# A change to a kernel

A Trainium2 kernel in raw Bass. Each change is traced through the code before it is run; then its result is given, and at the end why.

## The inputs

From the reference program:

~~~python
kernel_name = 'mk_xattn_ffn_d1_seqx_r8_fb1ef3'
~~~

The reference program's inputs, by name, type and shape:

~~~text
x: float32 [16, 128, 128]
ctx_1024: float32 [16, 128, 128]
mask_BxS2_if1: int32 [16, 128]
L0_xattn_Wq: float32 [128, 128]
L0_xattn_Wk: float32 [128, 128]
L0_xattn_Wv: float32 [128, 128]
L0_xattn_Wo: float32 [128, 128]
L0_ffn_wg: float32 [8, 128]
L0_ffn_w1: float32 [8, 256, 128]
L0_ffn_w3: float32 [8, 256, 128]
L0_ffn_w2: float32 [8, 128, 256]
~~~

## The kernel

This version passes the check below. Parts that the changes do not touch are left out, as marked.

~~~python
from contextlib import ExitStack
import numpy as np
import concourse.bass as bass
from concourse import mybir
F32 = mybir.dt.float32
F32R = mybir.dt.float32r
I32 = mybir.dt.int32
ALU = mybir.AluOpType
ACT = mybir.ActivationFunctionType
X = mybir.AxisListType.X
P = 128
B, S, D = 16, 128, 128
H, HD = 16, 8
NG, NJ = 4, 4
R = 32
QB = 4
NQ = B // QB
T = QB * S
E, I = 8, 256
NB = E * I // P
SCALE = float(HD) ** -0.5
NEG = -1.0e9 / SCALE
EPS = 1e-5
SH = 3
CT = 128
PHASES = (3, NQ - 3)
CAPS = [n * T for n in PHASES]
NTS = [(2 * c - E) // CT + E for c in CAPS]
NT = sum(NTS)
NC = CAPS[0] // CT
REGS = [c + CT for c in CAPS]
RW = D + 1
PAIRS = 2 * B * S
IN_RANGE = "counts are at most the capacity of a region, and the table ends in a minimum with the last row or expert"
XR, GR, YR = 15, 3, 14
def split_constant(v):
    bits = np.float32(v).view(np.uint32)
    hi = np.uint32(bits & np.uint32(0xFFFFF000)).view(np.float32)
    return float(hi), float(np.float32(np.float32(v) - hi))
C_ID, C_CQ, C_CK, C_ONE, C_HEAD, C_BATCH, C_LOW, C_BIAS = 0, 128, 129, 130, 132, 148, 152, 216
C_TRI, C_ALL, C_BASE, C_FULL, C_UPTO, C_IDS, C_TILE = 344, 472, 600, 616, 632, 696, 696 + 2 * B
C_N = C_TILE + NTS[0]
C_PAD, C_END = C_N, C_N + RW
def constants():
    c = np.zeros((P, C_END), np.float32)
    p = np.arange(P)
    r = p % R
    c[:, C_ID:C_ID + P] = np.eye(P)
    c[:, C_CQ] = np.where((r >= 16) & (r < 24), -1.0, np.where((r == 24) | (r == 25), 1.0, 0.0))
    c[:, C_CK] = np.where((r >= 8) & (r < 16), -1.0, 0.0)
    c[:, C_ONE] = (r == 24) | (r == 25)
    for h in range(H):
        c[:, C_HEAD + h] = p % H == h
    for b in range(QB):
        c[:, C_BATCH + b] = (p // H) % QB == b
    for e in range(E):
        c[:, C_LOW + E * e:C_LOW + E * e + e] = 1.0
    c[:, C_TRI:C_TRI + P] = p[:, None] < p[None, :]
    c[:, C_ALL:C_ALL + P] = 1.0
    c[:, C_FULL:C_FULL + NC] = CT * np.arange(NC)
    for e in range(E):
        for k in range(2):
            c[:, C_BASE + E * k + e] = REGS[k] * e
        c[:, C_UPTO + E * e:C_UPTO + E * e + e + 1] = 1.0
    for b in range(B):
        for k in range(2):
            first = 0 if b < QB * PHASES[0] else QB * PHASES[0]
            c[:, C_IDS + 2 * b + k] = k * CAPS[b // QB // PHASES[0]] + (b - first) * S + p
    c[:, C_TILE:C_TILE + NTS[0]] = np.arange(NTS[0])
    c[:, C_PAD + D] = np.int32(PAIRS).view(np.float32)
    hi, lo = split_constant(NEG)
    for j in range(NJ):
        c[0, C_BIAS + R * j + 24] = hi
        c[0, C_BIAS + R * j + 25] = lo
    return c
WORK_BANKS, STACK_BANKS = (6, 7), (0, 1, 6, 7)
EARLY_FILLS = {4: [("x2T", 0)], 6: [("lg", 0)], 10: [("rk", 0)], 12: [("x2T", 1)], 14: [("lg", 1)], 18: [("rk", 1)]}
LAST_FILLS = {2: [("x2T", 2)], 4: [("lg", 2)], 7: [("rk", 2)], 8: [("cn", 0)]}
WEIGHT_STEPS = {0: [0, 1], 2: [2, 3], 3: [4], 4: [5], 8: [6], 9: [7], 12: [8], 14: [9], 16: [10], 17: [11]}
END_FILLS = [("x2T", NQ - 1), ("lg", NQ - 1), ("rk", NQ - 1), ("cn", 1)]
def last_fills(tick):
    return LAST_FILLS.get(tick, [])
def slot_order():
    order = [("xT", 0)]
    for u in range(NQ):
        order += [("V", u)]
        if u:
            order += [("MT", u - 1)]
        order += [("st", u, k) for k in range(2 * NG)]
        order += [("xT", u + 1)] if u + 1 < NQ else [name for tick in EARLY_FILLS for name in EARLY_FILLS[tick]]
    order += [("MT", NQ - 1)]
    for tick in range(-1, NG * (QB + 1)):
        order += last_fills(tick)
    order += END_FILLS
    slot, bank_of, turn, used = {}, {}, {}, {}
    alternate = 0
    for n, name in enumerate(order):
        if name[0] == "st":
            bank = STACK_BANKS[name[-1] % 4]
            alternate = 0
        elif name in END_FILLS:
            bank = WORK_BANKS[1]
        else:
            bank = WORK_BANKS[alternate % 2]
            alternate += 1
        slot[name], bank_of[name], turn[name] = n, bank, used.get(bank, 0)
        used[bank] = used.get(bank, 0) + 1
    return slot, bank_of, turn, used
STACKS = [(0, 0), (1, 0), (1, 1), (1, 2), (1, 3), (0, 1), (0, 2), (0, 3)]
NS = len(STACKS)
def program(nc, x, ctx_in, mask, Wq, Wk, Wv, Wo, wg, w1, w3, w2, consts, xg, ys, out):
    slot, bank_of, turn, uses = slot_order()
    with ExitStack() as stack:
        def sb(name, shape, dt=F32):
            return stack.enter_context(nc.sbuf_tensor(name, shape, dt))
        def sem(name):
            return stack.enter_context(nc.semaphore(name))
# ... lines 118 to 134 left out
        which = sb("which", [P, QB, 2, E])
# ... lines 136 to 155 left out
        cT = sb("cT", [P, T])
        ck = sb("ck", [P, T])
        st_hi = sb("st_hi", [P, SH, T], F32R)
        st = sb("st", [P, 2, 2, NG, T], F32R)
        bd = sb("bd", [P, 6, NG * NJ * P], F32R)
        m_neg = sb("m_neg", [P, QB * H])
        m_hi = sb("m_hi", [P, QB * H], F32R)
        m_hl = sb("m_hl", [P, 2, QB * H])
        mT = sb("mT", [P, P])
        m_bd = sb("m_bd", [P, H, P], F32R)
        unused = sb("unused", [P, 1])
        big = sb("big", [P, 4, 2048])
        oT = w_nat[:, :, :].rearrange("p (k a) d -> p k (a d)", k=2)
        rz = sb("rz", [P, H])
        on = sb("on", [P, P])
        onT = sb("onT", [P, P])
        lg = sb("lg", [P, QB, E])
        lsum = sb("lsum", [P, QB])
        sel = sb("sel", [P, QB, E])
        dif = sb("dif", [P, QB, E])
        rank = sb("rank", [P, QB, E])
        th = sb("th", [P, QB, E])
        ew = sb("ew", [P, QB, E])
        raw13 = sb("raw13", [P, 2, NB * P])
        prob = [big[:, k, :].rearrange("p (h q) -> p h q", h=H) for k in range(2)]
        va = [big[:, 2 + k, 0:QB * H * R].rearrange("p (m r) -> p m r", r=R) for k in range(2)]
        def bd_slot(k, n):
            return bd[:, 3 * (1 - k) + n % 3, :].rearrange("p (g j q) -> p g j q", g=NG, j=NJ)
        wt = bd[:, :, :].rearrange("p w (k c) -> p w k c", k=NB)
        w3_lo = st[:, 0, 1, :, :].rearrange("p g (m c) -> p (g m) c", c=P)
        wt_hi = [wt[:, 0], wt[:, 2], wt[:, 4]]
        wt_lo = [wt[:, 1], w3_lo, wt[:, 5]]
        raw = [raw13[:, 0, :], raw13[:, 1, :], ctx_all[:, :, :].rearrange("p b d -> p (b d)")]
        def sent_rows(q):
            if q == 2:
                return st_hi[:, :, :].bitcast(F32).rearrange("p s t -> p (s t)")[:, 0:2 * QB * RW].rearrange("p (b k c) -> p b k c", b=QB, k=2)
            return rows2[:, q % 3, :, :, :]
        x2s = [cT, ck]
        def routing_scratch(q):
            gt, eq = (x2s[q % 2][:, k * QB * E * E:(k + 1) * QB * E * E].rearrange("p (b e f) -> p b e f", b=QB, e=E) for k in range(2))
            return gt, eq
        line = m_hl[:, :, :].rearrange("p a m -> p (a m)")
        got = raw13[:, :, :].rearrange("p k (b d) -> p k b d", b=B)
        o_sb = ctx_all
        ctxT = ctx_all[:, :, :].rearrange("p (u b) d -> p u (b d)", u=NQ)
        flat = st[:, :, :, :, :].rearrange("p a b g t -> p (a b g) t")
        g_hi = [flat[:, 8 + k, 0:I] for k in range(GR)]
        g_lo = [flat[:, 11 + k, 0:I] for k in range(GR)]
        t_hi = [flat[:, 14, k * CT:(k + 1) * CT] for k in range(2)]
        t_lo = [flat[:, 15, k * CT:(k + 1) * CT] for k in range(2)]
        space = big[:, :, :].rearrange("p a t -> p (a t)")
        sil = [space[:, k * I:(k + 1) * I] for k in range(2)]
        gg = [space[:, (2 + k) * I:(3 + k) * I] for k in range(2)]
        y_sb = [space[:, 2048 + k * D:2048 + (k + 1) * D] for k in range(YR)]
        acc = [space[:, 4 * I + k * D:4 * I + (k + 1) * D] for k in range(2)]
        xt = [space[:, 4096 + k * RW:4096 + (k + 1) * RW] for k in range(XR)]
        bank = [stack.enter_context(nc.psum_tensor(f"bank{k}", [P, 512], F32)) for k in range(8)]
        def work_bank(name):
            return bank[bank_of[name]]
        s1 = bank[0:4]
        s2 = [bank[2], bank[3]]
        ob = [bank[4], bank[5]]
        def s1_ring(u):
            return 2 if u else 4
        hb = [bank[0], bank[1]]
        tb = [bank[2][:, 0:CT], bank[6][:, 0:CT]]
        gb = [bank[3], bank[4]]
        yb = bank[5]
        in_c, in_w, in_wv, in_wo, in_wg, in_w13, in_w2 = (sem(n) for n in ("in_c", "in_w", "in_wv", "in_wo", "in_wg", "in_w13", "in_w2"))
        in_x = [sem(f"in_x{k}") for k in range(NQ)]
        in_ctx = [sem(f"in_ctx{k}") for k in range(NQ)]
        in_last = [sem(f"in_last{k}") for k in range(2)]
        in_mask = [sem(f"in_mask{k}") for k in range(NQ)]
        out_done = sem("out_done")
        sel_ready = sem("sel_ready")
        rows_ready, wgt_ready = sem("rows_ready"), sem("wgt_ready")
        sent = [[sem(f"sent{q}_{k}") for k in range(2)] for q in range(NQ)]
        tab_ready = sem("tab_ready")
        pad_ready = sem("pad_ready")
        padded = [sem(f"padded{k}") for k in range(2)]
        in_t = [sem(f"in_t{k}") for k in range(XR)]
        t_full, thi_ready, tlo_ready = sem("t_full"), sem("thi_ready"), sem("tlo_ready")
        ysb_out = [sem(f"ysb_out{k}") for k in range(YR)]
        in_g = [sem(f"in_g{k}") for k in range(NQ)]
        o_ready = sem("o_ready")
        work_full = sem("work_full")
        work_taken = {k: sem(f"work_taken{k}") for k in STACK_BANKS}
        dve_done = sem("dve_done")
        pool_done = sem("pool_done")
        ws_cleared, ws_ready = sem("ws_cleared"), sem("ws_ready")
        va_cleared = sem("va_cleared")
        setup_ready = sem("setup_ready")
        mask_ready = sem("mask_ready")
        var_ready = sem("var_ready")
        rstd_ready = sem("rstd_ready")
        xn_ready = sem("xn_ready")
        xhi_ready = sem("xhi_ready")
        ck_ready = sem("ck_ready")
        ckhi_ready, cklo_ready = sem("ckhi_ready"), sem("cklo_ready")
        sthi_ready = sem("sthi_ready")
        bd_cleared = sem("bd_cleared")
        kbd_ready = [sem(f"kbd_ready{k}") for k in range(3)]
        qbd_ready = [sem(f"qbd_ready{k}") for k in range(3)]
        s1_full, max_done = sem("s1_full"), sem("max_done")
        mhl_ready = sem("mhl_ready")
        mbd_ready = sem("mbd_ready")
        s2_full, prob_ready = sem("s2_full"), sem("prob_ready")
        o_full, oT_ready = sem("o_full"), sem("oT_ready")
        oq_full, on_ready = sem("oq_full"), sem("on_ready")
        on_full, onT_ready = sem("on_full"), sem("onT_ready")
        y_full, x2_done = sem("y_full"), sem("x2_done")
        whi_ready, wlo_ready = sem("whi_ready"), sem("wlo_ready")
        dif_ready, th_ready = sem("dif_ready"), sem("th_ready")
        h_full, gT_full = sem("h_full"), sem("gT_full")
        sil_ready, gg_ready = sem("sil_ready"), sem("gg_ready")
        ghi_ready, glo_ready = sem("ghi_ready"), sem("glo_ready")
        down_done = sem("down_done")
        ysb_ready = sem("ysb_ready")
        def into_sbuf(name):
            return work_taken[bank_of[name]]
        def taken(engine, name):
            engine.wait_ge(into_sbuf(name), turn[name] + 1)
        def stacks_in(engine, u, is_k):
            for k, (kind, _) in enumerate(STACKS):
                if kind == is_k:
                    taken(engine, ("st", u, k))
        def diagonal_in(engine, k, n):
            engine.wait_ge((kbd_ready if k else qbd_ready)[n % 3], 16 * NJ * (n // 3 + 1))
        x_d = x.rearrange("(u b) s d -> u s b d", b=QB)
        out_d = out.rearrange("(u b) s d -> u s b d", b=QB)
        mask_d = mask.rearrange("(u b) s -> u (b s)", b=QB)
        def stack_columns(ws):
            heads = ws[:, :, :, :].rearrange("p k g (j r) -> p (k g j) r", j=NJ)
            return heads[:, :, 0:3 * HD].rearrange("p h (t d) -> p h t d", t=3)
        def three_times(w):
            return w.rearrange("p k (h d) -> p (k h) d", d=HD).unsqueeze(2).to_broadcast([P, 2 * H, 3, HD])
        block = stack.enter_context(nc.Block())
        @block.sync
        def _(sp):
            def load(u):
                sp.dma_start(x_all[:, QB * u:QB * (u + 1), :], x_d[u]).then_inc(in_x[u], 16)
                sp.dma_start(ctxT[:, u, :], ctx_in[u]).then_inc(in_ctx[u], 16)
            sp.dma_start(x_all[:, 0:QB, :], x_d[0]).then_inc(in_x[0], 16)
            for k, w in enumerate((Wq, Wk)):
                sp.dma_start(w_nat[:, k, :], w).then_inc(in_w, 16)
            sp.dma_start(wvT[:, :], Wv).then_inc(in_wv, 16)
            sp.wait_ge(in_ctx[0], 16)
            for u in range(1, NQ):
                load(u)
            for k, w in enumerate((w1, w3)):
                sp.dma_start(raw[k], w).then_inc(in_w13, 16)
            def block_diagonal(k, n):
                u, b = divmod(n, QB)
                stacks_in(sp, u, k)
                if n >= 3:
                    sp.wait_ge(s1_full if k else s2_full, NG * (n - 2))
                else:
                    sp.wait_ge(bd_cleared, 3 if k else 6)
                for j in range(NJ):
                    rows = slice(R * j, R * (j + 1))
                    sp.dma_start(bd_slot(k, n)[rows, :, j, :].bitcast(F32), st[rows, u % 2, k, :, b * S:(b + 1) * S].bitcast(F32)
                                 ).then_inc((kbd_ready if k else qbd_ready)[n % 3], 16)
            for u in range(NQ + 1):
                if u == NQ:
                    sp.wait_ge(work_full, slot["V", NQ - 1] + 1)
                    sp.wait_ge(ck_ready, NQ)
                    sp.dma_start(raw[2], w2).then_inc(in_w2, 16)
                for k, b in ((1, 0), (1, 1), (1, 2), (0, 3), (1, 3)):
                    if k and u < NQ:
                        block_diagonal(1, QB * u + b)
                    if not k and u >= 1:
                        block_diagonal(0, QB * (u - 1) + b)
                if u < NQ:
                    block_diagonal(0, QB * u)
                    block_diagonal(0, QB * u + 1)
                    block_diagonal(0, QB * u + 2)
            def open_phase(f):
                sp.wait_ge(pad_ready, f + 1)
                sp.dma_start(xg[f][E * REGS[f]:E * REGS[f] + CT, :], consts[:, C_PAD:C_PAD + RW]).then_inc(padded[f], 16)
                _, at = nc.values_load_multi_w_load_instructions(pad[0:1, f, :], [mybir.EngineType.SP], min_val=0, max_val=E * REGS[f] - CT,
                                                                 skip_runtime_bounds_check_because=IN_RANGE)
                for row in at:
                    sp.dma_start(xg[f][bass.ds(row, CT), :], consts[:, C_PAD:C_PAD + RW]).then_inc(padded[f], 16)
                sp.wait_ge(tab_ready, f + 1)
                _, at = nc.values_load_multi_w_load_instructions(tab[0:1, 0, 32 * f:32 * f + NTS[f]], [mybir.EngineType.SP],
                                                                 min_val=0, max_val=E * REGS[f], skip_runtime_bounds_check_because=IN_RANGE)
                for q in (range(3) if f == 0 else range(3, NQ)):
                    for k in range(2):
                        sp.wait_ge(sent[q][k], 16 * QB)
                sp.wait_ge(padded[f], 16 * (E + 1))
                return list(at)
            rows = open_phase(0)
            sp.wait_ge(o_full, 3 * QB)
            for n in range(NT):
                f = int(n >= NTS[0])
                if n == NTS[0]:
                    rows += open_phase(1)
                if n >= XR:
                    sp.wait_ge(t_full, n - XR + 1)
                    sp.wait_ge(ysb_out[(n - XR) % YR], 16 * ((n - XR) // YR + 1))
                sp.dma_start(xt[n % XR], xg[f][bass.ds(rows[n], CT), :]).then_inc(in_t[n % XR], 16)
            def results_back(f):
                for k in range(YR):
                    sp.wait_ge(ysb_out[k], 16 * ((sum(NTS[0:f + 1]) - 1 - k) // YR + 1))
            results_back(0)
            for q in range(3):
                for k in range(2):
                    start = k * CAPS[0] + q * T
                    sp.dma_start(got[:, k, QB * q:QB * (q + 1), :],
                                 ys[0][start:start + T, :].rearrange("(b p) d -> p b d", p=P)).then_inc(in_g[q], 16)
            results_back(1)
            for half in range(2):
                for k in range(2):
                    b = QB * (NQ - 1) + half * QB // 2
                    start = k * CAPS[1] + half * T // 2
                    sp.dma_start(got[:, k, b:b + QB // 2, :],
                                 ys[1][start:start + T // 2, :].rearrange("(b p) d -> p b d", p=P)).then_inc(in_last[half], 16)
            for q in range(NQ - 1):
                sp.wait_ge(o_ready, q + 1)
                sp.dma_start(out_d[q], o_sb[:, QB * q:QB * (q + 1), :]).then_inc(out_done, 16)
            for half in range(2):
                b = half * QB // 2
                sp.wait_ge(o_ready, NQ + half)
                sp.dma_start(out_d[NQ - 1][:, b:b + QB // 2, :], o_sb[:, QB * (NQ - 1) + b:QB * (NQ - 1) + b + QB // 2, :]).then_inc(out_done, 16)
            sp.wait_ge(out_done, 16 * (NQ + 1))
        @block.tensor
        def _(pe):
            def claim(name):
                if turn[name]:
                    pe.wait_ge(into_sbuf(name), turn[name])
                return work_bank(name)
            def split_product(o, w_parts, m_parts, extra=None):
                pairs = [(w_parts[0], m_parts[0]), (w_parts[0], m_parts[1]), (w_parts[1], m_parts[0])]
                if extra is not None:
                    pairs.append(extra)
                for k, (w, m) in enumerate(pairs):
                    last = nc.tensor.matmul(o, w, m, start=(k == 0), stop=(k == len(pairs) - 1))
                return last
            def transpose4(name, pieces):
                o = claim(name)
                for k, piece in enumerate(pieces):
                    last = nc.tensor.transpose(o[0:piece.shape[1], P * k:P * k + piece.shape[0]], piece,
                                               ident[0:piece.shape[0], 0:piece.shape[0]])
                last.then_inc(work_full, 1)
            pe.wait_ge(in_c, 16)
            def heads_by_query(n):
                pe.wait_ge(oT_ready, n + 1)
                for half in range(2):
                    last = nc.tensor.transpose(ob[n % 2][:, (2 + half) * P:(3 + half) * P], oT[:, n % 2, half * P:(half + 1) * P], ident)
                last.then_inc(oq_full, 1)
            def heads_by_dim(n):
                pe.wait_ge(on_ready, n + 1)
                nc.tensor.transpose(ob[n % 2][:, 0:P], on[:, :], ident).then_inc(on_full, 1)
            def project_out(n):
                pe.wait_ge(onT_ready, n + 1)
                if n == 0:
                    pe.wait_ge(in_wo, 16)
                nc.tensor.matmul(ob[n % 2][:, P:2 * P], onT[:, :], wo_s[:, :], start=True, stop=True).then_inc(y_full, 1)
            def fill(name):
                kind, q = name
                if kind == "x2T":
                    pe.wait_ge(xn_ready, QB * (NQ + q + 1))
                    transpose4(name, [sent_rows(q)[:, b, 0, 0:D] for b in range(QB)])
                if kind == "lg":
                    o = claim(name)
# ... lines 421 to 426 left out
                if kind == "rk":
                    o = claim(name)
                    pe.wait_ge(sel_ready, q + 1)
                    nc.tensor.matmul(o[:, 0:QB * E], cst[:, C_TRI:C_TRI + P], sel[:, :, :].rearrange("p b e -> p (b e)"),
                                     start=True, stop=False)
                    nc.tensor.matmul(o[:, 0:QB * E], cst[:, C_ALL:C_ALL + P], cum[:, QB * q + q // 3:QB * (q + 1) + q // 3, :].rearrange("p b e -> p (b e)"),
                                     start=False, stop=True).then_inc(work_full, 1)
                if kind == "cn":
                    o = claim(name)
                    nc.tensor.matmul(o[:, 0:E], cst[:, C_ALL:C_ALL + P], cum[:, QB * 3 if q == 0 else B + 1, :], start=True, stop=True).then_inc(work_full, 1)
            def transpose_tokens(u):
                pe.wait_ge(xn_ready, QB * (u + 1))
                transpose4(("xT", u), [xn[:, b, :] for b in range(QB)])
            def transpose_maxima(u):
                pe.wait_ge(mhl_ready, u + 1)
                transpose4(("MT", u), [m_hl[:, :, :].rearrange("p a m -> p (a m)")])
# ... lines 443 to 499 left out
            for u in range(NQ + 1):
                front(u)
                for b in range(QB + 1):
                    for g in range(NG):
                        if u >= 1 and b < QB:
# ... lines 505 to 512 left out
                            nc.tensor.matmul(s2[k % 2][:, :], ones_b[:, b, :],
                                             m_bd[:, NJ * g:NJ * (g + 1), :].rearrange("p h q -> p (h q)"),
                                             start=True, stop=False)
                            nc.tensor.matmul(s2[k % 2][:, :], st[:, (u - 1) % 2, 1, g, b * S:(b + 1) * S],
                                             bd_slot(0, n)[:, g, :, :].rearrange("p j q -> p (j q)"),
                                             start=False, stop=True).then_inc(s2_full, 1)
                        if u < NQ and b >= 1:
                            n = QB * u + b - 1
# ... lines 521 to 543 left out
            def turn_tile(n):
                pe.wait_ge(in_t[n % XR], 16 * (n // XR + 1))
                if n >= 2:
                    pe.wait_ge(tlo_ready, n - 1)
                nc.tensor.transpose(tb[n % 2], xt[n % XR][:, 0:D], ident).then_inc(t_full, 1)
# ... lines 549 to 551 left out
            def hidden(n):
                pe.wait_ge(tlo_ready, n + 1)
                if n >= 2:
                    pe.wait_ge(gg_ready, n - 1)
                h = hb[n % 2]
                both = h[:, :].rearrange("p (k i) -> p k i", k=2)
                nc.tensor.matmul(both, t_lo[n % 2], first_high[:, :, bass.ds(col[n], I)], start=True, stop=False)
                nc.tensor.matmul(both, t_hi[n % 2], first_high[:, :, bass.ds(col[n], I)], start=False, stop=False)
                for k in range(2):
                    last = nc.tensor.matmul(h[:, k * I:(k + 1) * I], t_hi[n % 2], first_low[k][:, bass.ds(col[n], I)],
                                            start=False, stop=(k == 1))
                last.then_inc(h_full, 1)
            def turn_hidden(n):
                pe.wait_ge(gg_ready, n + 1)
                if n >= 2:
                    pe.wait_ge(glo_ready, n - 1)
                for c in range(2):
                    last = nc.tensor.transpose(gb[n % 2][:, c * P:(c + 1) * P], gg[n % 2][:, c * P:(c + 1) * P], ident)
                last.then_inc(gT_full, 1)
            def down(n):
                pe.wait_ge(glo_ready, n + 1)
                if n == 0:
                    pe.wait_ge(x2_done, B)
                else:
                    pe.wait_ge(ysb_ready, n)
                o = yb[:, 0:2 * D].rearrange("p (k d) -> p k d", k=2)
                for c in range(2):
                    w = second[:, :, bass.ds(col[n] + c * P, D)]
                    nc.tensor.matmul(o, g_hi[n % GR][:, c * P:(c + 1) * P], w, start=(c == 0), stop=False)
                    last = nc.tensor.matmul(o, g_lo[n % GR][:, c * P:(c + 1) * P], w, start=False, stop=(c == 1))
                last.then_inc(down_done, 1)
            pe.wait_ge(wlo_ready, 3 * NB // 4)
            for k in (0, 1, 6):
                pe.wait_ge(work_taken[k], uses[k])
            def columns(f):
                pe.wait_ge(tab_ready, f + 1)
                _, at = nc.values_load_multi_w_load_instructions(tab[0:1, 1, 32 * f:32 * f + NTS[f]], [mybir.EngineType.PE],
                                                                 min_val=0, max_val=(E - 1) * I, skip_runtime_bounds_check_because=IN_RANGE)
                return list(at)
# ... lines 591 to 615 left out
            def copy(o, i):
                return nc.scalar.activation(o, i, ACT.Copy)
            def full(name):
                act.wait_ge(work_full, slot[name] + 1)
# ... lines 620 to 623 left out
            def clear_diagonal(k):
                act.wait_ge(in_c, 16)
                nc.scalar.activation(bd[:, k, :], cst[:, C_ID:C_ID + 1].to_broadcast([P, NG * NJ * P]), ACT.Copy, scale=0.0
                                     ).then_inc(bd_cleared, 1)
# ... lines 628 to 632 left out
            def take_heads(n):
                act.wait_ge(o_full, n + 1)
                if n >= 2:
                    act.wait_ge(oq_full, n - 1)
                copy(oT[:, n % 2, :], ob[n % 2][:, 0:2 * P]).then_inc(oT_ready, 1)
            def take_normalised(n):
                act.wait_ge(on_full, n + 1)
                if n:
                    act.wait_ge(y_full, n)
                copy(onT[:, :], ob[n % 2][:, 0:P]).then_inc(onT_ready, 1)
            def take_weights(k):
                if k == 0:
                    act.wait_ge(in_w13, 32)
                    act.wait_ge(s1_full, NG * B)
                if k == NB // 2:
                    act.wait_ge(in_w2, 16)
                    act.wait_ge(s2_full, NG * (B - 2))
                copy(wt_hi[k // 4][:, 4 * (k % 4):4 * (k % 4) + 4, :].rearrange("p k c -> p (k c)"),
                     raw[k // 4][:, 512 * (k % 4):512 * (k % 4 + 1)]).then_inc(whi_ready, 1)
            def prepare(q):
                full(("x2T", q))
                if q >= 2:
                    act.wait_ge(work_full, slot["lg", q - 2] + 1)
                    act.wait_ge(rows_ready, q - 1)
                copy(x2s[q % 2][:, :], work_bank(("x2T", q))[:, :]).then_inc(into_sbuf(("x2T", q)), 1)
            def squash(q):
                act.wait_ge(dif_ready, q + 1)
                nc.scalar.activation(th[:, :, :], dif[:, :, :], ACT.Tanh, scale=0.5).then_inc(th_ready, 1)
            def next_tokens(u, step):
                if step == 1 and u < NQ:
                    full(("xT", u))
                    copy(x_hi[:, :], work_bank(("xT", u))[:, :]).then_inc(xhi_ready, 1)
                if step == 3 and u < NQ:
                    act.wait_ge(ck_ready, u + 1)
                    copy(ck_hi[:, :], ck[:, :]).then_inc(ckhi_ready, 1)
# ... lines 668 to 717 left out
                            if (b, g) in ((1, 1), (3, 1)):
                                prepare(b // 2)
                            if (b, g) in ((2, 2), (4, 3)):
                                squash(b // 3)
                        if b < QB:
                            n = QB * (u - 1) + b
                            k = NG * n + g
                            act.wait_ge(s2_full, k + 1)
                            if g == 0 and n >= 2:
                                act.wait_ge(o_full, n - 1)
                            nc.scalar.activation(prob[n % 2][:, NJ * g:NJ * (g + 1), :].rearrange("p h q -> p (h q)"),
                                                 s2[k % 2][:, :], ACT.Exp, scale=SCALE).then_inc(prob_ready, 1)
                        if u == NQ:
                            for k in WEIGHT_STEPS.get(NG * b + g, []):
                                take_weights(k)
                if u == 0:
                    for k in (3, 4, 5):
                        clear_diagonal(k)
                    for g in range(NG):
                        next_tokens(1, g)
            take_heads(B - 1)
            nc.scalar.activation(unused[:, :], cst[:, C_ONE:C_ONE + 1], ACT.Silu)
            def round_tile(n):
                act.wait_ge(t_full, n + 1)
                if n >= 2:
                    act.wait_ge(h_full, n - 1)
                copy(t_hi[n % 2], tb[n % 2]).then_inc(thi_ready, 1)
            def round_hidden(n):
                act.wait_ge(gT_full, n + 1)
                if n >= GR:
                    act.wait_ge(down_done, n - GR + 1)
                copy(g_hi[n % GR], gb[n % 2][:, 0:I]).then_inc(ghi_ready, 1)
            round_tile(0)
            for n in range(NT + 3):
                if n + 1 < NT:
                    round_tile(n + 1)
                if n < NT:
                    act.wait_ge(h_full, n + 1)
                    if n >= 2:
                        act.wait_ge(gg_ready, n - 1)
                    nc.scalar.activation(sil[n % 2], hb[n % 2][:, 0:I], ACT.Silu).then_inc(sil_ready, 1)
                if 1 <= n < NT + 1:
                    round_hidden(n - 1)
                if n == 1:
                    take_normalised(B - 1)
                if n == 5:
                    prepare(NQ - 1)
            squash(NQ - 1)
        @block.gpsimd
        def _(pool):
            steps = [0]
            def own(ins):
                steps[0] += 1
                ins.then_inc(pool_done, 1)
                pool.wait_ge(pool_done, steps[0])
            def load_mask(u):
                if u:
                    pool.wait_ge(mask_ready, u)
                pool.dma_start(mask_i[:, :], mask_d[u].partition_broadcast(P)).then_inc(in_mask[u], 16)
            load_mask(0)
            nc.gpsimd.memset(halves[:, :], -0.5)
            nc.gpsimd.memset(ws_hi[:, :, :, :].bitcast(F32), 0.0)
            nc.gpsimd.memset(ws_lo[:, :, :, :].bitcast(F32), 0.0).then_inc(ws_cleared, 1)
            def inverse_deviation(m):
                pool.wait_ge(var_ready, m + 1)
                own(nc.gpsimd.tensor_scalar(ve[:, :], mv[:, m, :, 1], EPS, None, ALU.add))
                nc.gpsimd.tensor_tensor(rstd[:, m, :], ve[:, :], halves[:, :], ALU.pow).then_inc(rstd_ready, 1)
            inverse_deviation(0)
            def mask_context(u):
                pool.wait_ge(in_ctx[u], 16)
                pool.wait_ge(mask_ready, u + 1)
                if u:
                    pool.wait_ge(cklo_ready, u)
                nc.gpsimd.tensor_tensor(ck[:, :], ctxT[:, u, :], keep[:, u % 2, :], ALU.mult).then_inc(ck_ready, 1)
            def send(n, k):
                f = n // QB // 3
                if n % QB:
                    pool.wait_ge(sent[n // QB][k], 16 * (n % QB))
                pool.indirect_dma_start(xg[f], bass.IndirectOffsetOnAxis(rows_i[:, n, k:k + 1], 0), sent_rows(n // QB)[:, n % QB, k, :],
                                        None, bounds_check=E * REGS[f] - CT - 1, oob_is_err=False).then_inc(sent[n // QB][k], 16)
            def send_quartet(q):
                pool.wait_ge(rows_ready, q + 1)
                for m in range(2 * QB):
                    send(QB * q + m // 2, m % 2)
            mask_context(0)
            load_mask(1)
            for u in range(NQ + 1):
                if u:
                    taken(pool, ("MT", u - 1))
                    if u >= 2:
                        pool.wait_ge(s2_full, NG * QB * (u - 1))
                    for g in range(NG):
                        nc.gpsimd.tensor_tensor(m_bd[:, NJ * g:NJ * (g + 1), :], mT[:, :].unsqueeze(1).to_broadcast([P, NJ, P]),
                                                cst[:, C_HEAD + NJ * g:C_HEAD + NJ * (g + 1)].unsqueeze(2).to_broadcast([P, NJ, P]),
                                                ALU.mult).then_inc(mbd_ready, 1)
                if u + 1 < NQ:
                    inverse_deviation(u + 1)
                    mask_context(u + 1)
                    if u + 2 < NQ:
                        load_mask(u + 2)
                if u + 1 == NQ:
                    inverse_deviation(NQ)
                    inverse_deviation(NQ + 1)
                    send_quartet(0)
            inverse_deviation(NQ + 2)
            send_quartet(1)
            send_quartet(2)
            inverse_deviation(NQ + 3)
            for n in range(NT):
                pool.wait_ge(ysb_ready, n + 1)
                pool.wait_ge(in_t[n % XR], 16 * (n // XR + 1))
                f = int(n >= NTS[0])
                if 2 <= n < NT - 6:
                    pool.wait_ge(ysb_out[(n - 2) % YR], 16 * ((n - 2) // YR + 1))
                pool.indirect_dma_start(ys[f], bass.IndirectOffsetOnAxis(xt[n % XR][:, D:RW].bitcast(I32), 0), y_sb[n % YR], None,
                                        bounds_check=2 * CAPS[f] - 1, oob_is_err=False).then_inc(ysb_out[n % YR], 16)
                if n == 8:
                    pool.wait_ge(rows_ready, NQ)
                if 8 <= n < 8 + 4 * QB and n % 2 == 0:
                    send(QB * (NQ - 1) + (n - 8) // 4, n // 2 % 2)
        @block.vector
        def _(dve):
            steps = [0]
            def mark(ins):
                steps[0] += 1
                ins.then_inc(dve_done, 1)
                return steps[0]
            def own(ins):
                dve.wait_ge(dve_done, mark(ins))
            def full(name):
                dve.wait_ge(work_full, slot[name] + 1)
            marked = [0]
            def row_statistics(n0, b):
                marked[0] = mark(nc.vector.bn_stats(stats[:, b, :], x_all[:, n0 + b, :]))
            def mean_variance(m):
                dve.wait_ge(dve_done, marked[0])
                for b in range(QB):
                    ins = nc.vector.bn_aggr(mv[:, m, b, :], stats[:, b, :])
                    if b < QB - 1:
                        mark(ins)
                ins.then_inc(var_ready, 1)
            def statistics(n0, m):
                for b in range(QB):
                    row_statistics(n0, b)
                mean_variance(m)
            def normalise_batch(n0, m, b):
                if b == 0:
                    dve.wait_ge(rstd_ready, m + 1)
                    if m == NQ + 3:
                        dve.wait_ge(sent[0][0], 16 * QB)
                        dve.wait_ge(sent[0][1], 16 * QB)
                    if m >= NQ:
                        nc.vector.tensor_copy(sent_rows(m - NQ)[:, :, :, D:RW].bitcast(I32),
                                              cst[:, C_IDS + 2 * n0:C_IDS + 2 * (n0 + QB)].rearrange("p (b k) -> p b k", k=2).unsqueeze(3))
                if m >= NQ:
                    nc.vector.tensor_scalar(sent_rows(m - NQ)[:, b, :, 0:D], x_all[:, n0 + b, :].unsqueeze(1).to_broadcast([P, 2, D]),
                                            mv[:, m, b, 0:1], rstd[:, m, b:b + 1], ALU.subtract, ALU.mult).then_inc(xn_ready, 1)
                    return
                nc.vector.tensor_scalar(xn[:, b, :], x_all[:, n0 + b, :], mv[:, m, b, 0:1], rstd[:, m, b:b + 1],
                                        ALU.subtract, ALU.mult).then_inc(xn_ready, 1)
            def normalise(n0, m):
                for b in range(QB):
                    normalise_batch(n0, m, b)
            def masks(u, step):
                if step == 0:
                    dve.wait_ge(in_mask[u], 16)
                    if u >= 2:
                        dve.wait_ge(work_full, slot["st", u - 2, NS - 1] + 1)
                        dve.wait_ge(ck_ready, u - 1)
                    marked[0] = mark(nc.vector.tensor_scalar(nokeep[:, u % 2, :], mask_i[:, :], 0, None, ALU.is_equal))
                else:
                    dve.wait_ge(dve_done, marked[0])
                    nc.vector.tensor_scalar(keep[:, u % 2, :], nokeep[:, u % 2, :].bitcast(F32), -1.0, 1.0, ALU.mult, ALU.add
                                            ).then_inc(mask_ready, 1)
            def clear_values(k):
                own(nc.vector.memset(va[k][:, :, :], 0.0))
                v = va[k].rearrange("p (m i j) r -> p m i j r", i=2, j=NJ)
                nc.vector.memset(v[:, :, 0, :, 16:17], 1.0)
                nc.vector.memset(v[:, :, 1, :, 17:18], 1.0).then_inc(va_cleared, 1)
            clear_values(0)
            dve.wait_ge(in_x[0], 16)
            statistics(0, 0)
            masks(0, 0)
            masks(0, 1)
            normalise(0, 0)
            nc.vector.memset(cum[:, 0:QB * 3 + 2:QB * 3 + 1, :], 0.0).then_inc(setup_ready, 1)
            dve.wait_ge(in_w, 32)
            dve.wait_ge(ws_ready, 1)
            nc.vector.tensor_tensor(stack_columns(ws_lo), three_times(w_nat[:, 0:2, :]), stack_columns(ws_hi).bitcast(F32), ALU.subtract
                                    ).then_inc(ws_ready, 1)
            nc.vector.tensor_copy(bias_w[:, :], cst[:, C_BIAS:C_BIAS + P])
            nc.vector.tensor_copy(ones_b[:, :, :], cst[:, C_BATCH:C_BATCH + QB].unsqueeze(2).to_broadcast([P, QB, P])
                                  ).then_inc(setup_ready, 1)
            def take_projection(n):
                dve.wait_ge(y_full, n + 1)
                nc.vector.tensor_tensor(x_all[:, n, :], ob[n % 2][:, P:2 * P], x_all[:, n, :], ALU.add).then_inc(x2_done, 1)
            def normalise_heads(n):
                dve.wait_ge(oq_full, n + 1)
                heads = ob[n % 2][:, 2 * P:4 * P].rearrange("p (m r) -> p m r", r=R)
                own(nc.vector.reciprocal(rz[:, :].rearrange("p (m i) -> p m i", i=2), heads[:, :, 16:18]))
                if n:
                    dve.wait_ge(on_full, n)
                nc.vector.tensor_tensor(on[:, :].rearrange("p (m i d) -> p m i d", i=2, d=HD),
                                        heads[:, :, 0:16].rearrange("p m (i d) -> p m i d", i=2),
                                        rz[:, :].rearrange("p (m i) -> p m i", i=2).unsqueeze(3).to_broadcast([P, 8, 2, HD]),
                                        ALU.mult).then_inc(on_ready, 1)
            def round_maxima():
                own(nc.vector.tensor_copy(m_hi[:, :], m_neg[:, :]))
                nc.vector.tensor_copy(m_hl[:, 0, :], m_hi[:, :].bitcast(F32))
                nc.vector.tensor_tensor(m_hl[:, 1, :], m_neg[:, :], m_hi[:, :].bitcast(F32), ALU.subtract).then_inc(mhl_ready, 1)
            def second_statistics(q):
                dve.wait_ge(x2_done, QB * (q + 1))
                statistics(QB * q, NQ + q)
            def routing_step(q, k):
                gt, eq = routing_scratch(q)
                other = lg[:, :, :].unsqueeze(2).to_broadcast([P, QB, E, E])
                this = lg[:, :, :].unsqueeze(3).to_broadcast([P, QB, E, E])
                lower = cst[:, C_LOW:C_LOW + E * E].rearrange("p (e f) -> p e f", e=E).unsqueeze(1).to_broadcast([P, QB, E, E])
                if k == 0:
                    full(("lg", q))
                    nc.vector.tensor_copy(lg[:, :, :].rearrange("p b e -> p (b e)"),
                                          work_bank(("lg", q))[:, 0:QB * E]).then_inc(into_sbuf(("lg", q)), 1)
                    taken(dve, ("lg", q))
                    own(nc.vector.tensor_tensor(eq, other, this, ALU.is_equal))
                    own(nc.vector.tensor_tensor(eq, eq, lower, ALU.mult))
                if k == 1:
                    own(nc.vector.tensor_tensor(gt, other, this, ALU.is_gt))
                    own(nc.vector.tensor_tensor(gt, gt, eq, ALU.add))
                    own(nc.vector.tensor_reduce(rank[:, :, :], gt, X, ALU.add))
                    own(nc.vector.tensor_scalar(sel[:, :, :], rank[:, :, :], 2.0, None, ALU.is_lt))
                if k == 2:
                    for b in range(QB):
# ... lines 950 to 954 left out
                    nc.vector.scalar_tensor_tensor(dif[:, :, :], lg[:, :, :], 2.0, lsum[:, :].unsqueeze(2).to_broadcast([P, QB, E]),
                                                   ALU.mult, ALU.subtract).then_inc(dif_ready, 1)
                    own(nc.vector.tensor_scalar(which[:, :, 0, :], rank[:, :, :], 0.0, None, ALU.is_equal))
                    own(nc.vector.tensor_scalar(which[:, :, 1, :], rank[:, :, :], 1.0, None, ALU.is_equal))
            def place_rows(q):
                full(("rk", q))
                ins = nc.vector.tensor_tensor(place[:, :, :], work_bank(("rk", q))[:, 0:QB * E].rearrange("p (b e) -> p b e", e=E),
                                              cst[:, C_BASE + E * (q // 3):C_BASE + E * (q // 3 + 1)].unsqueeze(1).to_broadcast([P, QB, E]), ALU.add)
                ins.then_inc(into_sbuf(("rk", q)), 1)
                taken(dve, ("rk", q))
                own(nc.vector.tensor_tensor(spread[:, :, :, :], place[:, :, :].unsqueeze(2).to_broadcast([P, QB, 2, E]), which[:, :, :, :],
                                            ALU.mult))
                own(nc.vector.tensor_reduce(line[:, 0:2 * QB].rearrange("p (b k) -> p b k", k=2), spread[:, :, :, :], X, ALU.add))
                nc.vector.tensor_copy(rows_i[:, QB * q:QB * (q + 1), :].rearrange("p b k -> p (b k)"), line[:, 0:2 * QB]).then_inc(rows_ready, 1)
                dve.wait_ge(rows_ready, q + 1)
            def weigh(q):
                dve.wait_ge(th_ready, q + 1)
                own(nc.vector.tensor_scalar(ew[:, :, :], th[:, :, :], 0.5, 0.5, ALU.mult, ALU.add))
                own(nc.vector.tensor_tensor(spread[:, :, :, :], ew[:, :, :].unsqueeze(2).to_broadcast([P, QB, 2, E]), which[:, :, :, :],
                                            ALU.mult))
                own(nc.vector.tensor_reduce(wgt[:, QB * q:QB * (q + 1), :], spread[:, :, :, :], X, ALU.add))
            def table(f, part):
                n = NTS[f]
                upto = cst[:, C_UPTO:C_UPTO + E * E].rearrange("p (e f) -> p e f", e=E)
                number = cst[:, C_TILE:C_TILE + n]
                c = CAPS[f] // CT
                need = x2s[f][:, 0:E * c].rearrange("p (e f) -> p e f", e=E)
                below = x2s[f][:, 0:E * E].rearrange("p (e f) -> p e f", e=E)
# ... lines 983 to 1001 left out
                if part == 2:
                    own(nc.vector.tensor_scalar(tab[:, 1, 32 * f:32 * f + n], expert, float(E - 1), float(I), ALU.min, ALU.mult))
                    own(nc.vector.tensor_tensor(first, number, first, ALU.subtract))
                    own(nc.vector.tensor_scalar(expert, expert, float(REGS[f]), None, ALU.mult))
                    own(nc.vector.scalar_tensor_tensor(spot, first, float(CT), expert, ALU.mult, ALU.add))
                    nc.vector.tensor_scalar(tab[:, 0, 32 * f:32 * f + n], spot, float(E * REGS[f]), None, ALU.min).then_inc(tab_ready, 1)
            def rest_of_weights(k):
                dve.wait_ge(whi_ready, k + 1)
                if k == NB // 2:
                    dve.wait_ge(s2_full, NG * (B - 1))
                piece = slice(4 * (k % 4), 4 * (k % 4) + 4)
                nc.vector.tensor_tensor(wt_lo[k // 4][:, piece, :].rearrange("p k c -> p (k c)"), raw[k // 4][:, 512 * (k % 4):512 * (k % 4 + 1)],
                                        wt_hi[k // 4][:, piece, :].rearrange("p k c -> p (k c)").bitcast(F32),
                                        ALU.subtract).then_inc(wlo_ready, 1)
            def split_tokens(u):
                full(("xT", u))
                dve.wait_ge(xhi_ready, u + 1)
                nc.vector.tensor_tensor(x_lo[:, :], work_bank(("xT", u))[:, :], x_hi[:, :].bitcast(F32),
                                        ALU.subtract).then_inc(into_sbuf(("xT", u)), 1)
# ... lines 1021 to 1119 left out
            def rest_of_tile(n):
                dve.wait_ge(thi_ready, n + 1)
                nc.vector.tensor_tensor(t_lo[n % 2], tb[n % 2], t_hi[n % 2].bitcast(F32), ALU.subtract).then_inc(tlo_ready, 1)
            def rest_of_hidden(n):
                dve.wait_ge(ghi_ready, n + 1)
                nc.vector.tensor_tensor(g_lo[n % GR], gb[n % 2][:, 0:I], g_hi[n % GR].bitcast(F32), ALU.subtract).then_inc(glo_ready, 1)
            def take_rows(n):
                dve.wait_ge(down_done, n + 1)
                if n >= YR:
                    dve.wait_ge(ysb_out[n % YR], 16 * (n // YR))
                nc.vector.tensor_reduce(y_sb[n % YR], yb[:, 0:2 * D].rearrange("p (k d) -> p d k", k=2), X, ALU.add).then_inc(ysb_ready, 1)
            def gather(b):
                if b >= QB * (NQ - 1):
                    if b % 2 == 0:
                        dve.wait_ge(in_last[b % QB // 2], 32)
                elif b % QB == 0:
                    dve.wait_ge(in_g[b // QB], 32)
                own(nc.vector.scalar_tensor_tensor(acc[b % 2], got[:, 0, b, :], wgt[:, b, 0:1], x_all[:, b, :], ALU.mult, ALU.add))
                ins = nc.vector.scalar_tensor_tensor(o_sb[:, b, :], got[:, 1, b, :], wgt[:, b, 1:2], acc[b % 2], ALU.mult, ALU.add)
                if b % QB == QB - 1 or b == QB * (NQ - 1) + 1:
                    ins.then_inc(o_ready, 1)
# ... lines 1141 to 1173 left out
_INS = ["x", "ctx_1024", "mask_BxS2_if1", "L0_xattn_Wq", "L0_xattn_Wk", "L0_xattn_Wv", "L0_xattn_Wo", "L0_ffn_wg",
        "L0_ffn_w1", "L0_ffn_w3", "L0_ffn_w2"]
def kernel(**inputs):
    import concourse.bacc as bacc
    from concourse.bass_utils import run_bass_kernel_spmd
    nc = bacc.Bacc("TRN2", target_bir_lowering=False, num_devices=1)
    arrays = {f"in_{name}": np.ascontiguousarray(inputs[name]) for name in _INS}
    for name in _INS[3:6]:
# ... lines 1182 to 1189 left out
    args = [nc.dram_tensor(name, a.shape, mybir.dt.from_np(a.dtype), kind="ExternalInput").ap() for name, a in arrays.items()]
    out = nc.dram_tensor("out", (B, S, D), F32, kind="ExternalOutput").ap()
    xg = [nc.dram_tensor(f"xg{f}", (E * r + CT, RW), F32, kind="Internal").ap() for f, r in enumerate(REGS)]
    ys = [nc.dram_tensor(f"ys{f}", (2 * c, D), F32, kind="Internal").ap() for f, c in enumerate(CAPS)]
# ... lines 1194 to 1196 left out
~~~

## The check

Each version is built for the chip and then run in the instruction-level simulator with its race detector on. The run must end, and the outputs must be finite and agree with the reference within bounds. A version can fail by a data race, a semaphore race, a deadlock, NaN or inf, wrong values, a read of memory that it has not written, or a refusal by the build. The simulator fills memory that was never written with NaN and refuses most reads of bytes that still belong to an earlier tile.

## Change 1, to the kernel above

~~~diff
--- before.py
+++ after.py
@@ -32,6 +32,7 @@
 RW = D + 1
 PAIRS = 2 * B * S
 IN_RANGE = "counts are at most the capacity of a region, and the table ends in a minimum with the last row or expert"
+SR = 3
 XR, GR, YR = 15, 3, 14
 def split_constant(v):
     bits = np.float32(v).view(np.uint32)
@@ -229,7 +230,7 @@
         out_done = sem("out_done")
         sel_ready = sem("sel_ready")
         rows_ready, wgt_ready = sem("rows_ready"), sem("wgt_ready")
-        sent = [[sem(f"sent{q}_{k}") for k in range(2)] for q in range(NQ)]
+        sent = [[sem(f"sent{q}_{k}") for k in range(SR)] for q in range(NQ)]
         tab_ready = sem("tab_ready")
         pad_ready = sem("pad_ready")
         padded = [sem(f"padded{k}") for k in range(2)]
@@ -340,8 +341,8 @@
                 _, at = nc.values_load_multi_w_load_instructions(tab[0:1, 0, 32 * f:32 * f + NTS[f]], [mybir.EngineType.SP],
                                                                  min_val=0, max_val=E * REGS[f], skip_runtime_bounds_check_because=IN_RANGE)
                 for q in (range(3) if f == 0 else range(3, NQ)):
-                    for k in range(2):
-                        sp.wait_ge(sent[q][k], 16 * QB)
+                    for k in range(SR):
+                        sp.wait_ge(sent[q][k], 16 * len(range(k, 2 * QB, SR)))
                 sp.wait_ge(padded[f], 16 * (E + 1))
                 return list(at)
             rows = open_phase(0)
@@ -791,10 +792,11 @@
                 nc.gpsimd.tensor_tensor(ck[:, :], ctxT[:, u, :], keep[:, u % 2, :], ALU.mult).then_inc(ck_ready, 1)
             def send(n, k):
                 f = n // QB // 3
-                if n % QB:
-                    pool.wait_ge(sent[n // QB][k], 16 * (n % QB))
+                m = 2 * (n % QB) + k
+                if m >= SR:
+                    pool.wait_ge(sent[n // QB][m % SR], 16 * (m // SR))
                 pool.indirect_dma_start(xg[f], bass.IndirectOffsetOnAxis(rows_i[:, n, k:k + 1], 0), sent_rows(n // QB)[:, n % QB, k, :],
-                                        None, bounds_check=E * REGS[f] - CT - 1, oob_is_err=False).then_inc(sent[n // QB][k], 16)
+                                        None, bounds_check=E * REGS[f] - CT - 1, oob_is_err=False).then_inc(sent[n // QB][m % SR], 16)
             def send_quartet(q):
                 pool.wait_ge(rows_ready, q + 1)
                 for m in range(2 * QB):
@@ -864,8 +866,8 @@
                 if b == 0:
                     dve.wait_ge(rstd_ready, m + 1)
                     if m == NQ + 3:
-                        dve.wait_ge(sent[0][0], 16 * QB)
-                        dve.wait_ge(sent[0][1], 16 * QB)
+                        for k in range(SR):
+                            dve.wait_ge(sent[0][k], 16 * len(range(k, 2 * QB, SR)))
                     if m >= NQ:
                         nc.vector.tensor_copy(sent_rows(m - NQ)[:, :, :, D:RW].bitcast(I32),
                                               cst[:, C_IDS + 2 * n0:C_IDS + 2 * (n0 + QB)].rearrange("p (b k) -> p b k", k=2).unsqueeze(3))
~~~

### Trace

1. Hunks in order.
 - `SR = 3` is a new module constant.
 - `sent` grows from `range(2)` to `range(SR)` per quartet: 8 semaphores become 12.
 - `open_phase` waits on three semaphores per quartet, each for `16 * len(range(k, 2 * QB, SR))`.
 - `send` computes `m = 2 * (n % QB) + k`, waits on `sent[n // QB][m % SR]` for `16 * (m // SR)` when `m >= SR`, and increments that same semaphore.
 - `normalise_batch`, at `m == NQ + 3`, waits on the three semaphores of quartet 0. Memory touched by the sends is unchanged: `rows_i`, `sent_rows`, `xg[f]`.

2. Does every `sent[q][j]` exist and fit? NQ = 16 // 4 = 4, so there are 12. Adding up the printed list: inputs 7 + 4 + 4 + 2 + 4 = 21; `out_done`, `sel_ready`, `rows_ready`, `wgt_ready` bring 25; `sent` 37; `tab_ready`, `pad_ready`, `padded` 41; `in_t` 56; three tile semaphores 59; `ysb_out` 73; `in_g` 77; `o_ready`, `work_full` 79; `work_taken` 83; the rest, `dve_done` to `ysb_ready`, about 48, giving about 131. The Trainium skill's overview gives 256 per NeuronCore. Reserved ones and any in unseen lines would have to exceed 120 for four more to matter. The space closes with wide room.

3. Does `m` in `send` follow the issue order? `send_quartet(q)` calls `send(QB * q + m // 2, m % 2)` for m = 0..7. Inside, 2 * (m // 2) + m % 2 is the same m. With q = 1, m = 5: n = 6, k = 1, n % 4 = 2, so 2 * 2 + 1 = 5. The two names `m` live in different functions, so neither clobbers the other.

4. The last quartet is issued inside the tile loop: `send(QB * (NQ - 1) + (n - 8) // 4, n // 2 % 2)` for even n from 8 to 22. n = 8 gives (12, 0), m = 0. n = 10 gives (12, 1), m = 1. n = 12 gives (13, 0), m = 2. n = 14 gives (13, 1), m = 3. n = 22 gives (15, 1), m = 7. All eight are issued in order.

5. Can different increments meet a wait in `send`? The sequence per quartet:
 - m = 0, 1, 2: no wait; semaphores 0, 1, 2.
 - m = 3: waits semaphore 0 for 16, the whole of m = 0, then increments it.
 - m = 4: semaphore 1 for 16; m = 5: semaphore 2 for 16.
 - m = 6: semaphore 0 for 32, so m = 3 is done; m = 7: semaphore 1 for 32, so m = 4 is done.

 The Trainium skill's DMA page warns that two DMAs in flight on one semaphore can pass a wait by mixed completions. Here each semaphore holds one in-flight DMA, because the wait precedes the next issue on it. The warning does not bite.

6. Do the final waits equal the totals? `len(range(0, 8, 3))` = 3 (0, 3, 6), `range(1, 8, 3)` = 3 (1, 4, 7), `range(2, 8, 3)` = 2 (2, 5). The thresholds are 48, 48, 32, summing to 8 DMAs of 16. A leftover wait at 64 would hang; the printed waits on `sent` are all in the changed hunks. Vector lines 1021 to 1119 and 1141 to 1173 are left out and not guessed at.

7. Does looser pacing put two writes to the same DRAM rows in flight? Formerly m = 3 waited for m = 1; now it waits for m = 0, so up to three sends of a quartet overlap. Each token-choice pair has its own row: `place` is `work_bank(("rk", q))` plus `C_BASE`, a per-expert running position, chosen by `which` for k. The rank matmul uses `C_TRI` with `sel` plus the `cum` counts, so positions differ across batches and between tokens, and the two choices go to different experts' regions. The skill requires unique indices within one DMA and these are unique across DMAs too. No extra overlap touches a shared row.

8. Padding against sends: `pad` gives a start row and CT rows are written there by SP. SP does not wait on the phase's `sent` before these writes; where nothing else orders them against sends, they rest on distinct rows, and neither side's rows are altered. The producer of `pad` is left out. In `open_phase` no padding write formerly waited for `sent`; `pad_ready` comes first and the `sent` waits come afterwards. So no direct wait was removed there.

9. Who overwrites a source a send may still be reading? `sent_rows(3)` is `rows2[:, 0]`, the slot of quartet 0. DVE writes it after `for k in range(SR): dve.wait_ge(sent[0][k], ...)`, at 48, 48, 32, before the `tensor_copy` of ids and the `tensor_scalar`. All eight reads have landed. That loop sits under `if m == NQ + 3`; `k` there is not otherwise used by the function. Quartets 1 and 2 use slot 1 and `st_hi`. Quartet 3 only reuses slot 0, and no printed later write reaches `st_hi`. `rows_i` has its own columns per n, so `place_rows(q + 1)` leaves earlier indices alone.

10. Was there an order carried only by Pool having waited on sends? At the end of a quartet Pool formerly had proof up to m = 5, now up to m = 4. After `send_quartet(2)` Pool runs `inverse_deviation(NQ + 3)`, writing `ve` and `rstd[:, m, :]`, neither read by a send. The tile scatters read `xt` and `y_sb`. `xt` comes from xg loads that SP issues after `open_phase`, which waits for all sends of the phase. Nothing rests on the lost wait for m = 5.

11. Can it hang? Each wait in `send` is for a DMA already issued by Pool, three back, without other conditions. SP's phase 1 wait needs `sent[3]`, issued by tile 22 of Pool. NTS[0] = (3072 - 8) // 128 + 8 = 31, so SP meets `open_phase(1)` at n = 31. Loading tile 30 needs `ysb_out` of tile 15 only. Tiles to 22 are loaded before it, so Pool gets there. DVE's `sent[0]` wait concerns quartet 0, sent before the tile loop. No cycle is added.

12. Values: the same rows go to the same addresses, and the extra in-flight DMA changes only timing. `f = n // QB // 3` is untouched.

13. Weighing: no fault found in the printed lines. The riskiest new access is the third overlapping scatter of a quartet whose source slot 0 is later reused by quartet 3; it is closed by the DVE waits at `16 * len(range(k, 2 * QB, SR))`. The residual risk is an unseen wait on `sent` or an unseen reuse of a source. The forecast is a pass.

Verdict before the run: it passes the check (chance of passing: 93 in 100).

### Result

The version passed the check. It also gave the right result on a Trainium2 chip.

## Why change 1 passed

A near version failed with a semaphore race:

~~~text
SemaphoreRace: Pool (I-5005) waits for semaphore $125 sent0_0 >= 16, which can be met by Pool (I-4996) (incremented it to 16) and also by Pool (I-5002) (incremented it to 32): on hardware the wait may pass after either.
~~~

From that version to this one:

~~~diff
--- before.py
+++ after.py
@@ -33,4 +33,5 @@
 PAIRS = 2 * B * S
 IN_RANGE = "counts are at most the capacity of a region, and the table ends in a minimum with the last row or expert"
+SR = 3
 XR, GR, YR = 15, 3, 14
 def split_constant(v):
@@ -230,5 +231,5 @@
         sel_ready = sem("sel_ready")
         rows_ready, wgt_ready = sem("rows_ready"), sem("wgt_ready")
-        sent = [[sem(f"sent{q}_{k}") for k in range(2)] for q in range(NQ)]
+        sent = [[sem(f"sent{q}_{k}") for k in range(SR)] for q in range(NQ)]
         tab_ready = sem("tab_ready")
         pad_ready = sem("pad_ready")
@@ -341,6 +342,6 @@
                                                                  min_val=0, max_val=E * REGS[f], skip_runtime_bounds_check_because=IN_RANGE)
                 for q in (range(3) if f == 0 else range(3, NQ)):
-                    for k in range(2):
-                        sp.wait_ge(sent[q][k], 16 * QB)
+                    for k in range(SR):
+                        sp.wait_ge(sent[q][k], 16 * len(range(k, 2 * QB, SR)))
                 sp.wait_ge(padded[f], 16 * (E + 1))
                 return list(at)
@@ -792,9 +793,9 @@
             def send(n, k):
                 f = n // QB // 3
-                m = 2 * (n % QB) + k - 3
-                if m >= 0:
-                    pool.wait_ge(sent[n // QB][m % 2], 16 * (m // 2 + 1))
+                m = 2 * (n % QB) + k
+                if m >= SR:
+                    pool.wait_ge(sent[n // QB][m % SR], 16 * (m // SR))
                 pool.indirect_dma_start(xg[f], bass.IndirectOffsetOnAxis(rows_i[:, n, k:k + 1], 0), sent_rows(n // QB)[:, n % QB, k, :],
-                                        None, bounds_check=E * REGS[f] - CT - 1, oob_is_err=False).then_inc(sent[n // QB][k], 16)
+                                        None, bounds_check=E * REGS[f] - CT - 1, oob_is_err=False).then_inc(sent[n // QB][m % SR], 16)
             def send_quartet(q):
                 pool.wait_ge(rows_ready, q + 1)
@@ -866,6 +867,6 @@
                     dve.wait_ge(rstd_ready, m + 1)
                     if m == NQ + 3:
-                        dve.wait_ge(sent[0][0], 16 * QB)
-                        dve.wait_ge(sent[0][1], 16 * QB)
+                        for k in range(SR):
+                            dve.wait_ge(sent[0][k], 16 * len(range(k, 2 * QB, SR)))
                     if m >= NQ:
                         nc.vector.tensor_copy(sent_rows(m - NQ)[:, :, :, D:RW].bitcast(I32),
~~~

The easiest break was letting three sends of a quartet be in flight while semaphores are shared. The near version kept two, incremented by `k`, yet waited on `sent[n // QB][m % 2]` for a send three back. For its fourth send, `m` is 0, so it waits for `sent0_0 >= 16`, meaning the first send. The third send, also `k` = 0, is already issued and increments the same semaphore.

The message says so: I-5005 can be met by I-4996 and I-5002. Likely these are the fourth send's wait, the first send and the third.

The rule is in the message and on the skill's DMA page: engines finish independently, so partial increments of two DMAs in flight can fill one threshold. One semaphore per in-flight slot avoids that.

`SR = 3` and `m % SR` give that. Sends 0, 3, 6 use semaphore 0; 1, 4, 7 use 1; 2, 5 use 2. `pool.wait_ge(sent[n // QB][m % SR], 16 * (m // SR))` waits for every earlier increment on that semaphore, at 16 or 32, before the next send on it. The chip run of the passing version was right; the near version on a chip is not run.

The trace in hindsight. The forecast was right. Step 5 decided it: each semaphore holds one DMA in flight. Two side claims are false. Step 2, "exceed 120": 256 - 131 leaves 125. Step 11, "needs `ysb_out` of tile 15 only": loading tile 30 also waits for `t_full` at 16, and `ysb_out[1]` at 32 covers tiles 1 and 15; the deadlock finding stands. Steps 7 and 8 lean on left-out lines for `cum` and `pad`, step 9 on unseen reuse of a source. The pass settles, for this input, the doubts about overlapping rows, source reuse and a hang.

To carry over. When more DMAs are allowed in flight by waiting further back, check that each increment a wait does not count is ordered after that wait or after the increments it counted; here semaphores rotate with the new depth and thresholds count all earlier increments.
